# Pairing of the edge groups' segment sums in one PSUM bank, with a longer message ring and a buffer shared by h1 and z

A Trainium2 kernel in raw Bass, reviewed for correctness before it was run.

## The reference

~~~python
import numpy as np
import jax
import jax.numpy as jnp
def _softmax(x, axis=-1):
    return jax.nn.softmax(x, axis=axis)
def _gelu(x):
    return jax.nn.gelu(x, approximate=True)
def _silu(x):
    return jax.nn.silu(x)
def _sigmoid(x):
    return jax.nn.sigmoid(x)
def _layernorm(x, axis=-1, eps=1e-05):
    m = jnp.mean(x, axis=axis, keepdims=True)
    v = jnp.var(x, axis=axis, keepdims=True)
    return (x - m) / jnp.sqrt(v + eps)
def _scatter_add(tgt, idx, src, axis=0):
    return tgt.at[idx].add(src)
def _segment_sum(src, seg, n):
    return jax.ops.segment_sum(src, seg, n)
kernel_name = 'mk_gnn_resnorm_d1_gnn_r8_62d724'
def setup_inputs(seed: int=0):
    np.random.seed(seed)
    _w = jnp.asarray
    def _rec_inputs():
        import jax
        import jax.numpy as jnp
        _gk = jax.random.key(seed)
        x = -0.0003929 + 0.9999 * jax.random.normal(jax.random.fold_in(_gk, 1), (8192, 256), jnp.float32)
        src = jax.random.randint(jax.random.fold_in(_gk, 2), (131072,), 0, 8192, jnp.int32)
        dst = jax.random.randint(jax.random.fold_in(_gk, 3), (131072,), 0, 8192, jnp.int32)
        _o = jnp.argsort(dst, stable=True)
        src = src[_o]
        dst = dst[_o]
        edge_attr_64 = 8.74812e-05 + 1.00005 * jax.random.normal(jax.random.fold_in(_gk, 12), (131072, 64), jnp.float32)
        return (x, src, dst, edge_attr_64)
    x, src, dst, edge_attr_64 = _rec_inputs()
    def _L0_gnn_setup():
        import math
        import jax, jax.numpy as jnp
        import numpy as np
        N, C, E, ED, B, H = (8192, 256, 131072, 64, 256, 4)
        NPG = N // B
        BN_EPS = 1e-05
        def _bn(h, gamma, beta):
            return h * (gamma / jnp.sqrt(1.0 + BN_EPS)) + beta
        key = jax.random.key(seed)
        ks = jax.random.split(key, 16)
        g = lambda k, shape, fan: (jax.random.normal(k, shape) / np.sqrt(fan)).astype(jnp.float32)
        x = jax.random.normal(ks[0], (N, C), dtype=jnp.float32)
        edge_index = jax.random.randint(ks[1], (2, E), 0, N)
        edge_attr = jax.random.normal(ks[2], (E, ED), dtype=jnp.float32)
        batch = jnp.repeat(jnp.arange(B), NPG)
        return {'x': x, 'edge_attr': edge_attr, 'w_e': g(ks[3], (ED, C), ED), 'b_e': jnp.zeros((C,), jnp.float32), 'w1': g(ks[4], (C, C), C), 'b1': jnp.zeros((C,), jnp.float32), 'w2': g(ks[5], (C, C), C), 'b2': jnp.zeros((C,), jnp.float32), 'bn1_g': jnp.ones((C,), jnp.float32), 'bn1_b': jnp.zeros((C,), jnp.float32), 'in_w': g(ks[6], (3 * C, C), C), 'in_b': jnp.zeros((3 * C,), jnp.float32), 'out_w': g(ks[7], (C, C), C), 'out_b': jnp.zeros((C,), jnp.float32), 'bn2_g': jnp.ones((C,), jnp.float32), 'bn2_b': jnp.zeros((C,), jnp.float32), 'm_w1': g(ks[8], (C, 2 * C), C), 'm_b1': jnp.zeros((2 * C,), jnp.float32), 'm_w2': g(ks[9], (2 * C, C), 2 * C), 'm_b2': jnp.zeros((C,), jnp.float32), 'bn3_g': jnp.ones((C,), jnp.float32), 'bn3_b': jnp.zeros((C,), jnp.float32), 'edge_index': edge_index, 'batch': batch}
    _L0_gnn_all = _L0_gnn_setup()
    _L0_gnn_in = {k: v for k, v in _L0_gnn_all.items() if k in ('w_e', 'b_e', 'w1', 'b1', 'w2', 'b2', 'bn1_g', 'bn1_b', 'in_w', 'in_b', 'out_w', 'out_b', 'bn2_g', 'bn2_b', 'm_w1', 'm_b1', 'm_w2', 'm_b2', 'bn3_g', 'bn3_b')}
    del _L0_gnn_all
    return {'x': x, 'src': src, 'dst': dst, 'edge_attr_64': edge_attr_64, 'L0_gnn_w_e': _L0_gnn_in['w_e'], 'L0_gnn_b_e': _L0_gnn_in['b_e'], 'L0_gnn_w1': _L0_gnn_in['w1'], 'L0_gnn_b1': _L0_gnn_in['b1'], 'L0_gnn_w2': _L0_gnn_in['w2'], 'L0_gnn_b2': _L0_gnn_in['b2'], 'L0_gnn_bn1_g': _L0_gnn_in['bn1_g'], 'L0_gnn_bn1_b': _L0_gnn_in['bn1_b'], 'L0_gnn_in_w': _L0_gnn_in['in_w'], 'L0_gnn_in_b': _L0_gnn_in['in_b'], 'L0_gnn_out_w': _L0_gnn_in['out_w'], 'L0_gnn_out_b': _L0_gnn_in['out_b'], 'L0_gnn_bn2_g': _L0_gnn_in['bn2_g'], 'L0_gnn_bn2_b': _L0_gnn_in['bn2_b'], 'L0_gnn_m_w1': _L0_gnn_in['m_w1'], 'L0_gnn_m_b1': _L0_gnn_in['m_b1'], 'L0_gnn_m_w2': _L0_gnn_in['m_w2'], 'L0_gnn_m_b2': _L0_gnn_in['m_b2'], 'L0_gnn_bn3_g': _L0_gnn_in['bn3_g'], 'L0_gnn_bn3_b': _L0_gnn_in['bn3_b']}
def reference(x, src, dst, edge_attr_64, L0_gnn_w_e, L0_gnn_b_e, L0_gnn_w1, L0_gnn_b1, L0_gnn_w2, L0_gnn_b2, L0_gnn_bn1_g, L0_gnn_bn1_b, L0_gnn_in_w, L0_gnn_in_b, L0_gnn_out_w, L0_gnn_out_b, L0_gnn_bn2_g, L0_gnn_bn2_b, L0_gnn_m_w1, L0_gnn_m_b1, L0_gnn_m_w2, L0_gnn_m_b2, L0_gnn_bn3_g, L0_gnn_bn3_b):
    import jax
    import jax.numpy as jnp
    def _L0_gnn_ref(x, edge_attr, w_e, b_e, w1, b1, w2, b2, bn1_g, bn1_b, in_w, in_b, out_w, out_b, bn2_g, bn2_b, m_w1, m_b1, m_w2, m_b2, bn3_g, bn3_b, edge_index, batch):
        import math
        import jax, jax.numpy as jnp
        import numpy as np
        N, C, E, ED, B, H = (8192, 256, 131072, 64, 256, 4)
        NPG = N // B
        BN_EPS = 1e-05
        def _bn(h, gamma, beta):
            return h * (gamma / jnp.sqrt(1.0 + BN_EPS)) + beta
        src, dst = (edge_index[0], edge_index[1])
        ea = edge_attr @ w_e + b_e
        msg = jax.nn.relu(x[src] + ea)
        agg = jax.ops.segment_sum(msg, dst, num_segments=N)
        t = x + agg
        h_local = jax.nn.relu(t @ w1 + b1) @ w2 + b2
        h_local = _bn(h_local + x, bn1_g, bn1_b)
        hd = x.reshape(B, NPG, C)
        qkv = hd @ in_w.T + in_b
        q, k, v = jnp.split(qkv, 3, axis=-1)
        dh = C // H
        rs = lambda a: a.reshape(B, NPG, H, dh).transpose(0, 2, 1, 3)
        q, k, v = (rs(q), rs(k), rs(v))
        scores = jnp.einsum('bhqd,bhkd->bhqk', q, k) / np.sqrt(dh)
        attn = jax.nn.softmax(scores, axis=-1)
        o = jnp.einsum('bhqk,bhkd->bhqd', attn, v).transpose(0, 2, 1, 3).reshape(B, NPG, C)
        h_attn = (o @ out_w.T + out_b).reshape(N, C)
        h_attn = _bn(h_attn + x, bn2_g, bn2_b)
        out = h_local + h_attn
        out = out + (jax.nn.relu(out @ m_w1 + m_b1) @ m_w2 + m_b2)
        return _bn(out, bn3_g, bn3_b)
    edge_index = jnp.stack([src, dst])
    batch0 = jnp.zeros((8192,), jnp.int32)
    x = _layernorm(x + _L0_gnn_ref(x, edge_attr_64, L0_gnn_w_e, L0_gnn_b_e, L0_gnn_w1, L0_gnn_b1, L0_gnn_w2, L0_gnn_b2, L0_gnn_bn1_g, L0_gnn_bn1_b, L0_gnn_in_w, L0_gnn_in_b, L0_gnn_out_w, L0_gnn_out_b, L0_gnn_bn2_g, L0_gnn_bn2_b, L0_gnn_m_w1, L0_gnn_m_b1, L0_gnn_m_w2, L0_gnn_m_b2, L0_gnn_bn3_g, L0_gnn_bn3_b, edge_index, batch0), axis=-1)
    return x
_drawn_inputs = setup_inputs
def setup_inputs(seed=0):
    import zlib
    import numpy as np
    out = dict(_drawn_inputs(seed))
    spreads = {'L0_gnn_b_e': (0.0, 0.1),
     'L0_gnn_b1': (0.0, 0.724),
     'L0_gnn_b2': (0.0, 0.568),
     'L0_gnn_bn1_g': (1.0, 0.2),
     'L0_gnn_bn1_b': (0.0, 0.624),
     'L0_gnn_in_b': (0.0, 0.464),
     'L0_gnn_out_b': (0.0, 0.577),
     'L0_gnn_bn2_g': (1.0, 0.554),
     'L0_gnn_bn2_b': (0.0, 0.637),
     'L0_gnn_m_b1': (0.0, 0.8),
     'L0_gnn_m_b2': (0.0, 0.697),
     'L0_gnn_bn3_g': (1.0, 0.2),
     'L0_gnn_bn3_b': (0.0, 0.8)}
    factors = {}
    for name, (base, spread) in spreads.items():
        noise = np.random.default_rng([zlib.crc32(name.encode()), seed]).standard_normal(out[name].shape)
        drawn = base * np.exp(spread * noise) if base else spread * noise
        out[name] = jnp.asarray(drawn.astype(out[name].dtype))
    for name, factor in factors.items():
        out[name] = (out[name] * factor).astype(out[name].dtype)
    return out
~~~

## The kernel before

This version passed the check below.

Parts that the change does not touch are left out, as marked.

~~~python
from contextlib import ExitStack
import concourse.bass as bass
from concourse import mybir
fp32 = mybir.dt.float32
i32 = mybir.dt.int32
ALU = mybir.AluOpType
ACT = mybir.ActivationFunctionType
AX = mybir.AxisListType
N, C, E, ED = 8192, 256, 131072, 64
H, NPG = 4, 32
DH = C // H
CC = C // 128
P = 128
TG = 8
GE = TG * P
NG = E // GE
PG = TG // 2
NP = NG * PG
IT = 32
GI = NG // IT
TI = GI * PG // 2
ND = NP // 2
NB = N // IT
NX = 8
NM = 8
NEA = 3
AHEAD = 3
SLACK = 1
BN_SCALE = 1.0 / (1.0 + 1e-5) ** 0.5
LN_EPS = 1e-5
PER = N // NG
SUB = 2
TS = TG // SUB
W = P // SUB
FULL = 512
NJ = N // FULL
RB = FULL // P
V_INB, V_B1, V_B2, V_G1, V_A1, V_OB, V_G2, V_A2, V_MB1, V_MB2, V_G3, V_A3 = (
    0, 6, 8, 10, 12, 14, 16, 18, 20, 24, 26, 28)
NV = 30
NXT, NOT = 3, 2
SCALE_TURN, FOLD_TURN, BIAS_TURN = 9, 11, 12
HEADS = {"q": (0, 1), "k": (2, 3), "sc": (4, 6), "soft": (5, 7), "v": (8, 9), "av": (11, 13)}
HEADS_EARLY = {"q": (0, 1), "k": (2, 3), "sc": (4, 5), "soft": (5, 6), "v": (7, 8), "av": (9, 10)}
def heads_base(J):
    return max(16 * J - 12, 12 * J)
BLOCKS = [(FULL * J, FULL) for J in range(12)] + [
    (6144 + 256 * n, 256) for n in range(6)] + [(7680 + 128 * n, 128) for n in range(4)]
NODES = {"w1": (0, 1), "B": (3, 5), "z": (4, 6), "m1": (7, 8, 9, 10), "m2": (11, 13),
         "T": (14, 15), "log": (15, 16), "y": (16, 17), "xn": (8, 9), "out": (17, 18)}
NODES_256 = {"w1": (0,), "B": (1,), "z": (2,), "m1": (2, 3), "m2": (4,), "T": (5,), "log": (6,),
             "y": (7,), "xn": (2,), "out": (8,)}
FIRST_256 = {12: 213, 13: 219, 14: 225, 15: 231, 16: 237, 17: 245}
NODES_128 = {
    18: {"w1": (249,), "B": (250,), "z": (251,), "m1": (251,), "m2": (252,), "T": (253,),
         "log": (254,), "y": (255,), "xn": (249,), "out": (256,)},
    19: {"w1": (252,), "B": (253,), "z": (254,), "m1": (254,), "m2": (255,), "T": (256,),
         "log": (257,), "y": (258,), "xn": (), "out": (259,)},
    20: {"w1": (256,), "B": (257,), "z": (258,), "m1": (258,), "m2": (259,), "T": (260,),
         "log": (261,), "y": (262,), "xn": (254,), "out": (263,)},
    21: {"w1": (257,), "B": (258,), "z": (259,), "m1": (259,), "m2": (260,), "T": (261,),
         "log": (261,), "y": (262,), "xn": (), "out": (263,)},
}
LASTB = 21
SUMS = {(2 * n + 3 if n < NG - 4 else 2 * n + 2): n for n in range(NG)}
TURNS = 264
CHUNKS = {"w1": CC, "B": CC, "m1": 2 * CC, "m2": CC}
def uses(b, stage):
    w = BLOCKS[b][1]
    if stage == "T":
        return max(1, w // 256)
    return max(1, CHUNKS[stage] * w // FULL)
def before(b, stage):
    return sum(uses(n, stage) for n in range(b))
def chunks(b, stage, use):
    w = BLOCKS[b][1]
    per = CHUNKS[stage] // uses(b, stage)
    return [(per * use + n, slice(n * w, (n + 1) * w)) for n in range(per)]
def nodes_in(turn, stages):
    found = []
    for b in range(len(BLOCKS)):
        if b < 12:
            plan, base = NODES, 16 * b + 21
        elif b < 18:
            plan, base = NODES_256, FIRST_256[b]
        else:
            plan, base = NODES_128[b], 0
        found += [(b, s, n) for s in stages for n, at in enumerate(plan[s]) if base + at == turn]
    return found
def heads_in(turn, stages):
    found = []
    for J in range(NJ):
        plan = HEADS_EARLY if J < 3 else HEADS
        found += [(J, s, n) for s in stages for n, at in enumerate(plan[s])
                  if heads_base(J) + at == turn]
    return found
def covering(first, last):
    return max(b for b, (n0, w) in enumerate(BLOCKS) if n0 < last and n0 + w > first)
def stores_before(unit):
    return sum(2 if 256 * u >= 7680 else 1 for u in range(unit % 2, unit, 2))
class Kept:
    pass
def gnn_layer(nc, t, out):
    k = Kept()
    k.t, k.out = t, out
    k.sum_dram = nc.dram_tensor("sum_dram", (N, C), fp32, kind="Internal").ap()
    k.oT_dram = nc.dram_tensor("oT_dram", (IT, P, CC, NB), fp32, kind="Internal").ap()
    with ExitStack() as ctx:
        def sb(name, shape, dt=fp32):
            return ctx.enter_context(nc.sbuf_tensor(name, shape, dt))
        k.bank = [ctx.enter_context(nc.psum_tensor(f"bank{n}", [P, 512], fp32)) for n in range(8)]
        k.EA, k.G = k.bank[0:4], k.bank[4]
        k.X = k.bank[5:8]
        k.XA, k.XN, k.KB = k.X
        k.aggT = sb("aggT", [P, CC, N])
        k.ident, k.iota = sb("ident", [P, P]), sb("iota", [P, W])
        k.even, k.eps = sb("even", [P, 1]), sb("eps", [P, 1])
        k.vecT = sb("vecT", [P, NV])
# ... lines 119 to 122 left out
        k.lohi = sb("lohi", [P, 6, SUB])
        k.bad = sb("bad", [P, 1])
        k.srcs = sb("srcs", [P, NG * TG], i32)
        k.rel = sb("rel", [P, NG, TG])
        k.we = sb("we", [P, C])
        k.iwT, k.owT = sb("iwT", [P, CC, 3 * C]), sb("owT", [P, CC, C])
        k.w1, k.w2 = sb("w1", [P, CC, C]), sb("w2", [P, CC, C])
        k.m1, k.m2 = sb("m1", [P, CC, 2 * C]), sb("m2", [P, 4, C])
        k.xg = sb("xg", [P, NX, 2 * C])
        k.ea = sb("ea", [P, NEA, 4 * P])
        k.msg = sb("msg", [P, NM, 2 * C])
        k.onehot = sb("onehot", [P, 2, TG, W])
        k.agg = sb("agg", [P, C])
        k.be_rows = k.agg
        k.xT = sb("xT", [P, NXT, CC, FULL])
        k.qT = sb("qT", [P, CC, FULL])
        k.kbd = sb("kbd", [P, CC, FULL // W, 2, W])
        k.vn = k.qT[:, :, :].rearrange("p c (a n) -> p (c a) n", n=C)
        k.dif, k.probT = sb("dif", [P, RB, H, NPG]), sb("probT", [P, 2, 2 * H, P])
        k.ex = k.prob = k.dif
        k.mx, k.sm, k.rs = sb("mx", [P, 2 * H]), sb("sm", [P, 2 * H]), sb("rs", [P, 2 * H])
        k.oT = sb("oT", [P, NOT, CC, FULL])
        k.h1, k.o = sb("h1", [P, CC, FULL]), sb("o", [P, CC, FULL])
        k.z, k.h2 = sb("z", [P, CC, FULL]), sb("h2", [P, 4, FULL])
        k.xn = sb("xn", [P, 2, 2, C])
        k.y = k.xn
        k.dst_g = k.h2[:, 0:2, :].rearrange("p c n -> p (c n)").bitcast(i32)
        k.dst_p = k.oT[:, 0, :, :].rearrange("p c (g t) -> p (c g) t", t=TG).bitcast(i32)
        k.gammas = k.xn[:, :, :, :].rearrange("p a b c -> p (a b) c")[:, 0:3, :]
        k.stats, k.mv = sb("stats", [P, 2, 2, 6]), sb("mv", [P, 2, 2, 2])
        k.logv, k.root = sb("logv", [P, 2, 2]), sb("root", [P, 2, 2])
        k.rstd, k.fix = sb("rstd", [P, 2]), sb("fix", [P, 2])
        program(nc, k)
def program(nc, k):
    t, EA, G, KB = k.t, k.EA, k.G, k.KB
    aggT, ident, vecT, s12 = k.aggT, k.ident, k.vecT, k.s12
    xg, ea, msg, onehot = k.xg, k.ea, k.msg, k.onehot
    with ExitStack() as ctx:
        def sem(name):
            return ctx.enter_context(nc.semaphore(name))
        s_src, s_src2, s_dstg, s_dstp = (sem(f"s_{n}_loaded") for n in (
            "src", "src_rest", "dst_groups", "dst_tiles"))
        s_we, s_vec, s_in, s_ow, s_w1, s_w2, s_m1, s_m2, s_gam = (
            sem(f"s_{n}_loaded") for n in ("we", "vectors", "in_w", "out_w", "w1", "w2",
                                           "m1", "m2", "gammas"))
        s_ber, s_kbd = sem("s_be_rows_loaded"), sem("s_kbd_cleared")
        s_ident, s_set, s_own = sem("s_ident"), sem("s_banks_set"), sem("s_setup_chain")
# ... lines 170 to 214 left out
        def _(sp):
# ... lines 216 to 219 left out
            def load_xT(J):
                if J >= NXT:
                    last = covering((J - NXT) * FULL, (J - NXT + 1) * FULL)
                    sp.wait_ge(s_o, before(last + 1, "B"))
                for two in range(2):
                    sp.dma_start(k.xT[:, J % NXT, :, two * NB:(two + 1) * NB],
# ... lines 226 to 240 left out
            for turn in range(TURNS):
# ... lines 242 to 255 left out
                for b, stage, use in nodes_in(turn, ("out", "xn")):
                    unit, sub = rows(b, use)
                    if stage == "out":
                        row = BLOCKS[b][0] + use * 256
                        count = (sub.stop - sub.start) * P
                        sp.wait_ge(s_y, before(b, "T") + use + 1)
                        sp.dma_start(k.out[row:row + count, :].rearrange("(b p) c -> p b c", p=P),
                                     k.y[:, unit % 2, sub, :]).then_inc(s_out[unit % 2], 16)
                    else:
                        if unit < 2:
# ... lines 266 to 281 left out
        def _(pool):
            nc.gpsimd.memset(ident[:, :], 0.0).then_inc(s_ident, 1)
            pool.wait_ge(s_ident, 1)
            nc.gpsimd.affine_select(out=ident[:, :], in_=ident[:, :], compare_op=ALU.not_equal,
# ... lines 286 to 291 left out
            for q in range(NP):
                if q == 0:
                    pool.wait_ge(s_src, 16)
                if q == 8 * PG:
                    pool.wait_ge(s_src2, 16)
                if q >= NX and q % 2 == 0:
                    pool.wait_ge(s_seed, q - NX + 2)
                for n in range(2):
                    at = 2 * q + n
                    pool.indirect_dma_start(
                        xg[:, q % NX, n * C:(n + 1) * C], None,
                        t["x"],
                        bass.IndirectOffsetOnAxis(k.srcs[:, at:at + 1], 0)
                    ).then_inc(s_xg[q % NX], 16)
            with pool.If(pool.value_load(k.bad_i[0:1, 0:1], min_val=0, max_val=1) > 0):
# ... lines 307 to 309 left out
        def _(act):
            nc.scalar.preload_act_table_set("natural_log_exp_and_others")
            act.dma_start(k.be_rows[:, :], t["be_rows"]).then_inc(s_ber, 16)
            act.dma_start(k.we[:, :], t["we"]).then_inc(s_we, 16)
            act.dma_start(vecT[:, :], t["vec"]).then_inc(s_vec, 16)
            act.dma_start(k.iwT[:, :, :], t["in_w"]).then_inc(s_in, 16)
            act.dma_start(k.gammas[:, :, :], t["gammas"]).then_inc(s_gam, 16)
            act.dma_start(k.owT[:, :, :], t["out_w"]).then_inc(s_ow, 16)
            act.dma_start(k.w1[:, :, :], t["w1"]).then_inc(s_w1, 16)
            act.dma_start(k.w2[:, :, :], t["w2"]).then_inc(s_w2, 16)
            act.dma_start(k.m1[:, :, :], t["m1"]).then_inc(s_m1, 16)
            act.dma_start(k.m2[:, :, :], t["m2"]).then_inc(s_m2, 16)
            def message(q):
                act.wait_ge(s_prod, q // 2 + 1)
                nc.scalar.activation(msg[:, q % NM, :], EA[q % 4][:, :], ACT.Relu
                                     ).then_inc(s_msg, 1)
            def copy_agg(n):
                act.wait_ge(s_seg, n + 1)
                nc.scalar.copy(k.agg[:, :], G[:, 0:C]).then_inc(s_agg, 1)
            def attention(J, stage, n):
                X = k.XA
                if stage == "q":
                    if J == 0 and n == 0:
                        act.wait_ge(s_vec, 16)
                    act.wait_ge(s_qk, 4 * J + n + 1)
                    nc.scalar.activation(k.qT[:, n, :], X[:, :], ACT.Identity,
                                         bias=vecT[:, V_INB + n:V_INB + n + 1]).then_inc(s_qkc, 1)
                if stage == "k":
                    if J == 0 and n == 0:
                        act.wait_ge(s_kbd, 1)
                    act.wait_ge(s_qk, 4 * J + 2 + n + 1)
                    for h in range(2):
                        of = slice(h * DH, (h + 1) * DH)
                        ins = nc.scalar.activation(
                            k.kbd[of, n, :, h, :], X[of, :].rearrange("p (r n) -> p r n", n=W),
                            ACT.Identity, bias=vecT[of, V_INB + 2 + n:V_INB + 3 + n])
                    ins.then_inc(s_qkc, 1)
                if stage == "soft":
# ... lines 348 to 351 left out
                if stage == "v":
                    act.wait_ge(s_v, 2 * J + n + 1)
                    nc.scalar.copy(k.vn[:, 2 * n:2 * n + 2, :].rearrange("p b c -> p (b c)"),
                                   X[:, :]).then_inc(s_vc, 1)
                if stage == "av":
                    act.wait_ge(s_av, 2 * J + n + 1)
                    if J >= NOT and n == 0:
                        act.wait_ge(s_ost[J % NOT], 32 * (J // NOT))
                    nc.scalar.copy(k.oT[:, J % NOT, :, n * NB:(n + 1) * NB],
                                   X[:, :].rearrange("p (c n) -> p c n", c=CC)).then_inc(s_oc, 1)
            def node(b, stage, use):
                at = cols(b)
                if stage == "w1":
                    act.wait_ge(s_p1, before(b, "w1") + use + 1)
                    for c, of in chunks(b, "w1", use):
                        ins = nc.scalar.activation(k.h1[:, c, at], bank(b, "w1")[:, of], ACT.Relu,
                                                   bias=vecT[:, V_B1 + c:V_B1 + c + 1])
                    ins.then_inc(s_h1, 1)
                if stage == "z":
                    act.wait_ge(s_o, before(b, "B") + use + 1)
                    if b == 0 and use == 0:
                        act.wait_ge(s_bias, 1)
                    for c, _ in chunks(b, "B", use):
                        ins = nc.scalar.activation(k.z[:, c, at], k.o[:, c, at], ACT.Identity,
                                                   bias=k.c3[:, c:c + 1], scale=s12[:, 4 + c:5 + c])
                    ins.then_inc(s_z, 1)
                if stage == "m1":
                    act.wait_ge(s_p3, before(b, "m1") + use + 1)
                    for c, of in chunks(b, "m1", use):
                        ins = nc.scalar.activation(k.h2[:, c, at], bank(b, "m1")[:, of], ACT.Relu,
                                                   bias=k.mb1[:, c:c + 1])
                    ins.then_inc(s_h2, 1)
                if stage == "log":
                    v = before(b, "T") + use
                    _, sub = rows(b, use)
                    act.wait_ge(s_mv, v + 1)
                    nc.scalar.activation(k.logv[:, v % 2, sub], k.mv[:, v % 2, sub, 1], ACT.Ln,
                                         bias=k.eps[:, 0:1]).then_inc(s_log, 1)
                    act.wait_ge(s_log, v + 1)
                    nc.scalar.activation(k.root[:, v % 2, sub], k.logv[:, v % 2, sub], ACT.Exp,
                                         scale=-0.5).then_inc(s_root, 1)
            for turn in range(TURNS):
                for q in (2 * turn, 2 * turn + 1):
                    if q < NP:
                        message(q)
                if turn in SUMS:
                    copy_agg(SUMS[turn])
                for J, stage, n in heads_in(turn, ("q", "k", "soft", "v", "av")):
                    attention(J, stage, n)
                for b, stage, use in nodes_in(turn, ("z", "w1", "m1", "log")):
                    node(b, stage, use)
            with act.If(act.value_load(k.bad_i[0:1, 0:1], min_val=0, max_val=1) > 0):
                act.wait_ge(s_go, 1)
                general_scalar(nc, k, g, act)
        @block.vector
        def _(dve):
            made, soft = [0], [0]
            def step_of(ins):
                ins.then_inc(s_own, 1)
# ... lines 411 to 418 left out
            X = k.XN
# ... lines 420 to 422 left out
            dve.wait_ge(s_ber, 16)
            step_of(nc.vector.tensor_copy(KB[:, 0:C], k.be_rows[:, :]))
            dve.wait_ge(s_dstg, 16)
            by_sub = k.dst_g[:, :].rearrange("p (s e) -> p s e", s=SUB)
# ... lines 427 to 515 left out
                ).then_inc(s_seed, 1)
            def make_onehot(n):
                if n >= 2:
                    dve.wait_ge(s_seg, n - 1)
                nc.vector.tensor_tensor(
                    onehot[:, n % 2, :, :],
                    KB[:, C:C + W].unsqueeze(1).to_broadcast([P, TG, W]),
                    k.rel[:, n, :].unsqueeze(2).to_broadcast([P, TG, W]),
                    ALU.is_equal).then_inc(s_oh, 1)
            def add_agg(n):
                at = [nc.vector.value_load(k.base_i[0:1, sub, n:n + 1], min_val=0, max_val=N - W)
                      for sub in range(SUB)]
                dve.wait_ge(s_aggT, n + 1)
                if n:
                    dve.wait_ge(s_added, n)
                if n == 0:
                    for m in range(AHEAD - 1):
                        dve.wait_ge(s_pre[m], 16)
                block = n // GI + AHEAD - 1
                if n % GI == 0 and block < IT:
                    dve.wait_ge(s_pre[block % 2], 16 * (block // 2 + 1))
                sums = G[:, 0:C].rearrange("p (c n) -> p c n", n=P)
                for sub in range(SUB):
                    if sub:
                        dve.wait_ge(s_half, n + 1)
                    window = aggT[:, :, bass.ds(at[sub], W)]
                    nc.vector.tensor_tensor(window, sums[:, :, sub * W:(sub + 1) * W], window,
                                            ALU.add).then_inc(s_added if sub else s_half, 1)
            def attention(J, stage, n):
                quarter = [slice(m * NPG, (m + 1) * NPG) for m in range(P // NPG)]
                scores = k.XA[:, :].rearrange("p (a n) -> p a n", n=W)
                dif = k.dif[:, 2 * n:2 * n + 2, :, :].rearrange("p r h n -> p (r h) n")
                if stage == "sc":
                    dve.wait_ge(s_sc, 2 * J + n + 1)
                    for m, g in enumerate(quarter):
                        own = slice(m % 2 * NPG, m % 2 * NPG + NPG)
                        ins = nc.vector.tensor_reduce(k.mx[g, :], scores[g, :, own], AX.X, ALU.max)
                    soft_of(ins)
                    dve.wait_ge(s_soft, soft[0])
                    for m, g in enumerate(quarter):
                        own = slice(m % 2 * NPG, m % 2 * NPG + NPG)
                        ins = nc.vector.tensor_tensor(
                            dif[g, :, :], scores[g, :, own],
# ... lines 559 to 576 left out
            def node(b, stage, use):
                at = cols(b)
                J, of_slab = part(b)
                if stage == "B":
                    dve.wait_ge(s_p2, before(b, "B") + use + 1)
                    for c, of in chunks(b, "B", use):
                        ins = nc.vector.scalar_tensor_tensor(
                            k.o[:, c, at], k.xT[:, J % NXT, c, of_slab], s12[:, 6 + c:7 + c],
                            bank(b, "B")[:, of], ALU.mult, ALU.add)
                    ins.then_inc(s_o, 1)
                if stage == "m2":
                    dve.wait_ge(s_p4, before(b, "m2") + use + 1)
                    if use == 0:
                        dve.wait_ge(s_z, before(b + 1, "B"))
                    for c, of in chunks(b, "m2", use):
                        ins = nc.vector.tensor_tensor(k.z[:, c, at], bank(b, "m2")[:, of],
# ... lines 593 to 613 left out
                if stage == "y":
                    root, fix, rstd = k.root[:, v % 2, sub], k.fix[:, sub], k.rstd[:, sub]
                    dve.wait_ge(s_root, v + 1)
                    nc.vector.scalar_tensor_tensor(fix, root, -0.5, root, ALU.mult, ALU.mult
# ... lines 618 to 625 left out
                    for n in range(count):
                        m = sub.start + n
                        ins = nc.vector.tensor_scalar(row[:, n, :], row[:, n, :], mv[:, n, 0:1],
                                                      k.rstd[:, m:m + 1], ALU.subtract, ALU.mult)
                    ins.then_inc(s_y, 1)
            seed(0)
            seed(1)
            make_onehot(0)
            for turn in range(TURNS):
                for q in (2 * turn + 2, 2 * turn + 3):
                    if q < NP:
                        seed(q)
                if turn == 0:
                    nc.vector.memset(k.kbd[0:DH, :, :, 1, :], 0.0)
                    nc.vector.memset(k.kbd[DH:P, :, :, 0, :], 0.0).then_inc(s_kbd, 1)
                if turn == 1:
                    step_of(nc.vector.memset(k.probT[:, :, :, :], 0.0))
                    settle()
                if turn - 1 in SUMS:
                    add_agg(SUMS[turn - 1])
                if turn % 2 == 1 and 1 <= turn // 2 < NG:
                    make_onehot(turn // 2)
                weights(turn)
                for J, stage, n in heads_in(turn, ("sc", "soft")):
                    attention(J, stage, n)
                for b, stage, use in nodes_in(turn, ("B", "m2", "T", "y")):
                    node(b, stage, use)
            with dve.If(dve.value_load(k.bad_i[0:1, 0:1], min_val=0, max_val=1) > 0):
                dve.wait_ge(s_go, 1)
                general_vector(nc, k, g, dve)
        @block.tensor
        def _(pe):
            def product(to, blocks, stationary, moving, start=True, stop=True, skip=False):
                for c in range(blocks):
                    ins = nc.tensor.matmul(to, stationary(c), moving(c),
                                           start=start and c == 0, stop=stop and c == blocks - 1,
                                           skip_group_check=skip)
                return ins
            X = k.XN
            pe.wait_ge(s_ident, 2)
            for b in EA:
                for n in range(4):
                    ins = nc.tensor.matmul(b[:, n * P:(n + 1) * P], ident[:, :], ident[:, :],
                                           start=n == 0, stop=n == 3, skip_group_check=True)
            ins.then_inc(s_set, 1)
            pe.wait_ge(s_base, 1)
            for n, row in enumerate((k.lohi[:, 2, 0:1], k.lohi[:, 2, 1:2], k.lohi[:, 0, 0:1])):
                ins = nc.tensor.transpose(X[:, n * P:(n + 1) * P], row.to_broadcast([P, P]),
                                          ident[:, :])
            ins.then_inc(s_baseT, 1)
            pe.wait_ge(s_we, 16)
            def products(d):
# ... lines 678 to 681 left out
                for two in range(2):
                    for pair in range(2):
                        rows = slice(pair * ED, (pair + 1) * ED)
                        at = (2 * h + two) * P
                        ins = nc.tensor.matmul(EA[(2 * d + pair) % 4][:, two * C:(two + 1) * C],
                                               ea[rows, n % NEA, at:at + P], k.we[rows, :],
                                               start=False, stop=True,
                                               skip_group_check=True)
                ins.then_inc(s_prod, 1)
            def sum_group(n):
                pe.wait_ge(s_msg, PG * (n + 1))
                pe.wait_ge(s_oh, n + 1)
                if n:
                    pe.wait_ge(s_added, n)
                for tile in range(TS):
                    for sub in range(SUB):
                        at = sub * TS + tile
                        q, two = PG * n + at // 2, at % 2
                        ins = nc.tensor.matmul(G[sub * W:(sub + 1) * W, 0:C],
                                               onehot[:, n % 2, at, :],
                                               msg[:, q % NM, two * C:(two + 1) * C],
                                               start=tile == 0, stop=tile == TS - 1)
                ins.then_inc(s_seg, 1)
            def transpose_agg(n):
                pe.wait_ge(s_agg, n + 1)
                for c in range(CC):
                    ins = nc.tensor.transpose(G[:, c * P:(c + 1) * P],
                                              k.agg[:, c * P:(c + 1) * P], ident[:, :])
                ins.then_inc(s_aggT, 1)
            def weights(turn):
                if turn == FOLD_TURN:
                    pe.wait_ge(s_scaled, 1)
                    pe.wait_ge(s_vec, 16)
                    pe.wait_ge(s_spread, 1)
                    for b in range(CC):
                        ins = product(X[:, b:b + 1], CC,
                                      lambda c: k.owT[:, c, b * P:(b + 1) * P],
                                      lambda c: vecT[:, V_INB + 4 + c:V_INB + 5 + c])
                    ins.then_inc(s_fold, 1)
                if turn == BIAS_TURN:
                    pe.wait_ge(s_c0, 1)
                    pe.wait_ge(s_m1, 16)
                    for b in range(4):
                        ins = product(X[:, 4 + b:5 + b], CC,
                                      lambda c: k.m1[:, c, b * P:(b + 1) * P],
                                      lambda c: k.c0[:, c:c + 1])
                    ins.then_inc(s_mc, 1)
            def attention(J, stage, n):
                xT, XA = k.xT[:, J % NXT, :, :], k.XA
                if stage in ("q", "k"):
                    m = n if stage == "q" else 2 + n
                    if m == 0:
                        if J == 0:
                            pe.wait_ge(s_in, 16)
                        else:
                            pe.wait_ge(s_oc, 2 * J)
                        pe.wait_ge(s_xT[J % NXT], 32 * (J // NXT + 1))
                    else:
                        pe.wait_ge(s_qkc, 4 * J + m)
                    product(XA[:, :], CC, lambda c: k.iwT[:, c, m * P:(m + 1) * P],
# ... lines 742 to 783 left out
            def node(b, stage, use):
# ... lines 785 to 787 left out
                if stage == "w1":
                    if use:
                        pe.wait_ge(s_h1, before(b, "w1") + use)
                    else:
                        if b == 0:
                            pe.wait_ge(s_w1, 16)
                            pe.wait_ge(s_bias, 1)
                        elif b < 18:
                            pe.wait_ge(s_r, before(b, "T"))
                        elif b == 18:
                            pe.wait_ge(s_oc, 2 * NJ)
                        elif b < LASTB:
                            pe.wait_ge(s_r, before(b - 1, "T"))
                        pe.wait_ge(s_added, min((n0 + w) // PER + SLACK, NG))
                    for c, of in chunks(b, "w1", use):
                        ins = product(to[:, of], CC, lambda a: k.w1[:, a, c * P:(c + 1) * P],
                                      lambda a: aggT[:, a, n0:n0 + w])
                    ins.then_inc(s_p1, 1)
                if stage == "B":
                    early = b == LASTB
                    if use:
                        pe.wait_ge(s_o, before(b, "B") + use)
                    else:
                        pe.wait_ge(s_oc, (n0 + w + NB - 1) // NB)
# ... lines 812 to 816 left out
                    if not use:
                        pe.wait_ge(s_h1, before(b + 1, "w1"))
                    for c, of in chunks(b, "B", use):
                        if not early:
# ... lines 821 to 825 left out
                if stage == "m1":
                    if use:
                        pe.wait_ge(s_h2, before(b, "m1") + use)
                    else:
                        pe.wait_ge(s_o, before(b + 1, "B"))
                    for c, of in chunks(b, "m1", use):
                        ins = product(to[:, of], CC, lambda a: k.m1[:, a, c * P:(c + 1) * P],
                                      lambda a: k.o[:, a, at])
                    ins.then_inc(s_p3, 1)
                if stage == "m2":
                    if use:
                        pe.wait_ge(s_yT, before(b, "m2") + use)
                    else:
                        pe.wait_ge(s_h2, before(b + 1, "m1"))
                    for c, of in chunks(b, "m2", use):
                        ins = product(to[:, of], 4, lambda a: k.m2[:, a, c * P:(c + 1) * P],
                                      lambda a: k.h2[:, a, at])
                    ins.then_inc(s_p4, 1)
                if stage == "T":
                    if use:
                        pe.wait_ge(s_r, before(b, "T") + use)
                    else:
                        pe.wait_ge(s_yT, before(b + 1, "m2"))
                    for n in range(min(w, 256) // P):
                        row = at.start + use * 256 + n * P
                        for c in range(CC):
                            ins = nc.tensor.transpose(to[:, n * C + c * P:n * C + (c + 1) * P],
                                                      k.z[:, c, row:row + P], ident[:, :])
                    ins.then_inc(s_t, 1)
            for turn in range(TURNS):
                if turn < ND:
                    products(turn)
                if turn - 1 in SUMS:
                    transpose_agg(SUMS[turn - 1])
                if turn in SUMS:
                    sum_group(SUMS[turn])
                weights(turn)
                for J, stage, n in heads_in(turn, ("q", "k", "sc", "v", "av")):
                    attention(J, stage, n)
                for b, stage, use in nodes_in(turn, ("T", "m2", "m1", "B", "w1")):
                    node(b, stage, use)
            with pe.If(pe.value_load(k.bad_i[0:1, 0:1], min_val=0, max_val=1) > 0):
                pe.wait_ge(s_go, 1)
                general_tensor(nc, k, g, pe)
class General:
    TILES, BLOCKS = E // P, N // P
    def __init__(self, sem):
        self.init, self.load, self.x, self.rows, self.store = (sem(n) for n in (
# ... lines 874 to 878 left out
        self.turn, self.block, self.blockT, self.placed, self.wl = (sem(n) for n in (
            "s_general_turn", "s_block_loaded", "s_block_transposed", "s_block_placed",
            "s_we_rows"))
        self.nl, self.p1, self.h1, self.p2, self.o, self.z = (sem(n) for n in (
            "s_g_loaded", "s_g_w1", "s_g_h1", "s_g_w2", "s_g_out", "s_g_z"))
        self.p3, self.h2, self.p4, self.norm, self.y, self.out = (sem(n) for n in (
            "s_g_m1", "s_g_h2", "s_g_m2", "s_g_norm", "s_g_y", "s_g_stored"))
        self.log, self.root = sem("s_g_log"), sem("s_g_root")
# ... lines 887 to 897 left out
def general_sync(nc, k, g, sp):
# ... lines 899 to 904 left out
    sp.dma_start(b.we[0:ED, :], t["we"][0:ED, :]).then_inc(g.we, 16)
    sp.dma_start(b.we[ED:ED + 1, :], t["be_rows"][0:1, :]).then_inc(g.we, 16)
    with sp.Fori(0, g.TILES) as n:
        sp.wait_ge(g.free, n + 1)
# ... lines 909 to 952 left out
def general_scalar(nc, k, g, act):
    b, X = General.buffers(k), k.X
    with act.Fori(0, g.TILES) as n:
        act.wait_ge(g.T, n + 1)
        nc.scalar.copy(b.featT[0:ED, :], k.bank[0][0:ED, 0:P]).then_inc(g.featT, 1)
    with act.Fori(0, IT) as j:
        act.wait_ge(g.p1, j + 1)
        for c in range(CC):
            ins = nc.scalar.activation(k.h1[:, c, 0:NB], X[2][:, c * NB:(c + 1) * NB], ACT.Relu,
                                       bias=k.vecT[:, V_B1 + c:V_B1 + c + 1])
        ins.then_inc(g.h1, 1)
        act.wait_ge(g.o, j + 1)
        for c in range(CC):
# ... lines 966 to 969 left out
        for c in range(4):
            ins = nc.scalar.activation(k.h2[:, c, 0:NB], X[c // 2][:, c % 2 * NB:(c % 2 + 1) * NB],
                                       ACT.Relu, bias=k.mb1[:, c:c + 1])
        ins.then_inc(g.h2, 1)
        act.wait_ge(g.norm, 6 * j + 3)
        nc.scalar.activation(k.logv[:, 0, :], k.mv[:, 0, :, 1], ACT.Ln, bias=k.eps[:, 0:1]
# ... lines 976 to 1053 left out
def general_tensor(nc, k, g, pe):
# ... lines 1055 to 1057 left out
    with pe.Fori(0, g.TILES) as n:
        pe.wait_ge(g.dst, n + 1)
        nc.tensor.transpose(bank[1][:, 0:P], b.dst_f.to_broadcast([P, P]), ident[:, :])
        nc.tensor.transpose(bank[0][0:ED, 0:P], b.feat, ident[:, :]).then_inc(g.T, 1)
        pe.wait_ge(g.featT, n + 1)
        nc.tensor.matmul(bank[2][:, 0:C], b.featT, b.we, start=True, stop=True
                         ).then_inc(g.prod, 1)
        pe.wait_ge(g.msg, 2 * n + 2)
        nc.tensor.matmul(bank[3][:, 0:C], b.same, b.msg, start=True, stop=True).then_inc(g.sum, 1)
    with pe.Fori(0, g.BLOCKS) as n:
        pe.wait_ge(g.block, 16 * n + 16)
# ... lines 1069 to 1079 left out
    with pe.Fori(0, IT) as j:
# ... lines 1081 to 1086 left out
        ins.then_inc(g.p1, 1)
        pe.wait_ge(g.h1, j + 1)
        pe.sem_inc(g.turn, 1)
        for n in range(CC):
# ... lines 1091 to 1101 left out
        ins.then_inc(g.p3, 1)
        pe.wait_ge(g.h2, j + 1)
        pe.wait_ge(g.z, j + 1)
        pe.sem_inc(g.turn, 1)
# ... lines 1106 to 1113 left out
def kernel(**inputs):
# ... lines 1115 to 1142 left out
    for name, a in laid.items():
        a = np.ascontiguousarray(a)
        arrays[f"in_{name}_dram"] = a
        t[name] = nc.dram_tensor(f"in_{name}_dram", a.shape, _mybir.dt.from_np(a.dtype),
                                 kind="ExternalInput").ap()
    out = nc.dram_tensor("out_0_dram", (N, C), fp32, kind="ExternalOutput").ap()
# ... lines 1149 to 1152 left out
~~~

## The change

The change sums two groups of edges at a time: odd groups use the left half of bank G and even groups the right half. One ScalarE copy of 512 columns then serves both groups, and the transposes and window adds follow two turns later. The last seven groups stay single so that the tail of the node blocks is not delayed. The message ring grows to ten slots to cover the longer wait, paid for by letting `z` live in `h1` and moving the `z` stage after both `B` uses.

~~~diff
--- before.py
+++ after.py
@@ -21,9 +21,9 @@
 TI = GI * PG // 2
 ND = NP // 2
 NB = N // IT
 NX = 8
-NM = 8
+NM = 10
 NEA = 3
 AHEAD = 3
 SLACK = 1
 BN_SCALE = 1.0 / (1.0 + 1e-5) ** 0.5
@@ -45,9 +45,9 @@
 def heads_base(J):
     return max(16 * J - 12, 12 * J)
 BLOCKS = [(FULL * J, FULL) for J in range(12)] + [
     (6144 + 256 * n, 256) for n in range(6)] + [(7680 + 128 * n, 128) for n in range(4)]
-NODES = {"w1": (0, 1), "B": (3, 5), "z": (4, 6), "m1": (7, 8, 9, 10), "m2": (11, 13),
+NODES = {"w1": (0, 1), "B": (3, 5), "z": (6, 7), "m1": (7, 8, 9, 10), "m2": (11, 13),
          "T": (14, 15), "log": (15, 16), "y": (16, 17), "xn": (8, 9), "out": (17, 18)}
 NODES_256 = {"w1": (0,), "B": (1,), "z": (2,), "m1": (2, 3), "m2": (4,), "T": (5,), "log": (6,),
              "y": (7,), "xn": (2,), "out": (8,)}
 FIRST_256 = {12: 213, 13: 219, 14: 225, 15: 231, 16: 237, 17: 245}
@@ -61,9 +61,19 @@
     21: {"w1": (257,), "B": (258,), "z": (259,), "m1": (259,), "m2": (260,), "T": (261,),
          "log": (261,), "y": (262,), "xn": (), "out": (263,)},
 }
 LASTB = 21
-SUMS = {(2 * n + 3 if n < NG - 4 else 2 * n + 2): n for n in range(NG)}
+PAIRS = 61
+SINGLES = {245: 121, 247: 122, 249: 123, 250: 124, 252: 125, 254: 126, 256: 127}
+def summed(turn):
+    if turn in SINGLES:
+        return (SINGLES[turn],)
+    m = turn // 4
+    if turn % 4 == 2 and m < PAIRS:
+        return (2 * m - 1, 2 * m) if m else (0,)
+    return ()
+def added(turn):
+    return summed(turn - 1) if turn - 1 in SINGLES else summed(turn - 2) if turn % 4 == 0 and turn else ()
 TURNS = 264
 CHUNKS = {"w1": CC, "B": CC, "m1": 2 * CC, "m2": CC}
 def uses(b, stage):
     w = BLOCKS[b][1]
@@ -97,8 +107,12 @@
 def covering(first, last):
     return max(b for b, (n0, w) in enumerate(BLOCKS) if n0 < last and n0 + w > first)
 def stores_before(unit):
     return sum(2 if 256 * u >= 7680 else 1 for u in range(unit % 2, unit, 2))
+def half(n):
+    return slice(0, C) if n % 2 else slice(C, 2 * C)
+def copies(n):
+    return (n + 1) // 2 + 1 if n < 2 * PAIRS - 1 else PAIRS + n - (2 * PAIRS - 1) + 1
 class Kept:
     pass
 def gnn_layer(nc, t, out):
     k = Kept()
@@ -131,10 +145,10 @@
         k.xg = sb("xg", [P, NX, 2 * C])
         k.ea = sb("ea", [P, NEA, 4 * P])
         k.msg = sb("msg", [P, NM, 2 * C])
         k.onehot = sb("onehot", [P, 2, TG, W])
-        k.agg = sb("agg", [P, C])
-        k.be_rows = k.agg
+        k.agg = sb("agg", [P, 2 * C])
+        k.be_rows = k.agg[:, 0:C]
         k.xT = sb("xT", [P, NXT, CC, FULL])
         k.qT = sb("qT", [P, CC, FULL])
         k.kbd = sb("kbd", [P, CC, FULL // W, 2, W])
         k.vn = k.qT[:, :, :].rearrange("p c (a n) -> p (c a) n", n=C)
@@ -142,9 +156,9 @@
         k.ex = k.prob = k.dif
         k.mx, k.sm, k.rs = sb("mx", [P, 2 * H]), sb("sm", [P, 2 * H]), sb("rs", [P, 2 * H])
         k.oT = sb("oT", [P, NOT, CC, FULL])
         k.h1, k.o = sb("h1", [P, CC, FULL]), sb("o", [P, CC, FULL])
-        k.z, k.h2 = sb("z", [P, CC, FULL]), sb("h2", [P, 4, FULL])
+        k.z, k.h2 = k.h1, sb("h2", [P, 4, FULL])
         k.xn = sb("xn", [P, 2, 2, C])
         k.y = k.xn
         k.dst_g = k.h2[:, 0:2, :].rearrange("p c n -> p (c n)").bitcast(i32)
         k.dst_p = k.oT[:, 0, :, :].rearrange("p c (g t) -> p (c g) t", t=TG).bitcast(i32)
@@ -322,11 +336,12 @@
             def message(q):
                 act.wait_ge(s_prod, q // 2 + 1)
                 nc.scalar.activation(msg[:, q % NM, :], EA[q % 4][:, :], ACT.Relu
                                      ).then_inc(s_msg, 1)
-            def copy_agg(n):
-                act.wait_ge(s_seg, n + 1)
-                nc.scalar.copy(k.agg[:, :], G[:, 0:C]).then_inc(s_agg, 1)
+            def copy_agg(groups):
+                of = slice(0, 2 * C) if len(groups) == 2 else half(groups[0])
+                act.wait_ge(s_seg, groups[-1] + 1)
+                nc.scalar.copy(k.agg[:, of], G[:, of]).then_inc(s_agg, 1)
             def attention(J, stage, n):
                 X = k.XA
                 if stage == "q":
                     if J == 0 and n == 0:
@@ -367,9 +382,9 @@
                         ins = nc.scalar.activation(k.h1[:, c, at], bank(b, "w1")[:, of], ACT.Relu,
                                                    bias=vecT[:, V_B1 + c:V_B1 + c + 1])
                     ins.then_inc(s_h1, 1)
                 if stage == "z":
-                    act.wait_ge(s_o, before(b, "B") + use + 1)
+                    act.wait_ge(s_o, before(b + 1, "B"))
                     if b == 0 and use == 0:
                         act.wait_ge(s_bias, 1)
                     for c, _ in chunks(b, "B", use):
                         ins = nc.scalar.activation(k.z[:, c, at], k.o[:, c, at], ACT.Identity,
@@ -393,10 +408,10 @@
             for turn in range(TURNS):
                 for q in (2 * turn, 2 * turn + 1):
                     if q < NP:
                         message(q)
-                if turn in SUMS:
-                    copy_agg(SUMS[turn])
+                if summed(turn):
+                    copy_agg(summed(turn))
                 for J, stage, n in heads_in(turn, ("q", "k", "soft", "v", "av")):
                     attention(J, stage, n)
                 for b, stage, use in nodes_in(turn, ("z", "w1", "m1", "log")):
                     node(b, stage, use)
@@ -524,18 +539,18 @@
                     ALU.is_equal).then_inc(s_oh, 1)
             def add_agg(n):
                 at = [nc.vector.value_load(k.base_i[0:1, sub, n:n + 1], min_val=0, max_val=N - W)
                       for sub in range(SUB)]
-                dve.wait_ge(s_aggT, n + 1)
+                dve.wait_ge(s_aggT, n + 2 if n % 2 and n < 2 * PAIRS - 1 else n + 1)
                 if n:
                     dve.wait_ge(s_added, n)
                 if n == 0:
                     for m in range(AHEAD - 1):
                         dve.wait_ge(s_pre[m], 16)
                 block = n // GI + AHEAD - 1
                 if n % GI == 0 and block < IT:
                     dve.wait_ge(s_pre[block % 2], 16 * (block // 2 + 1))
-                sums = G[:, 0:C].rearrange("p (c n) -> p c n", n=P)
+                sums = G[:, half(n)].rearrange("p (c n) -> p c n", n=P)
                 for sub in range(SUB):
                     if sub:
                         dve.wait_ge(s_half, n + 1)
                     window = aggT[:, :, bass.ds(at[sub], W)]
@@ -640,10 +655,10 @@
                     nc.vector.memset(k.kbd[DH:P, :, :, 0, :], 0.0).then_inc(s_kbd, 1)
                 if turn == 1:
                     step_of(nc.vector.memset(k.probT[:, :, :, :], 0.0))
                     settle()
-                if turn - 1 in SUMS:
-                    add_agg(SUMS[turn - 1])
+                for n in added(turn):
+                    add_agg(n)
                 if turn % 2 == 1 and 1 <= turn // 2 < NG:
                     make_onehot(turn // 2)
                 weights(turn)
                 for J, stage, n in heads_in(turn, ("sc", "soft")):
@@ -690,24 +705,24 @@
                 ins.then_inc(s_prod, 1)
             def sum_group(n):
                 pe.wait_ge(s_msg, PG * (n + 1))
                 pe.wait_ge(s_oh, n + 1)
-                if n:
+                if n % 2 or n > 2 * PAIRS - 2:
                     pe.wait_ge(s_added, n)
                 for tile in range(TS):
                     for sub in range(SUB):
                         at = sub * TS + tile
                         q, two = PG * n + at // 2, at % 2
-                        ins = nc.tensor.matmul(G[sub * W:(sub + 1) * W, 0:C],
+                        ins = nc.tensor.matmul(G[sub * W:(sub + 1) * W, half(n)],
                                                onehot[:, n % 2, at, :],
                                                msg[:, q % NM, two * C:(two + 1) * C],
                                                start=tile == 0, stop=tile == TS - 1)
                 ins.then_inc(s_seg, 1)
             def transpose_agg(n):
-                pe.wait_ge(s_agg, n + 1)
+                pe.wait_ge(s_agg, copies(n))
                 for c in range(CC):
-                    ins = nc.tensor.transpose(G[:, c * P:(c + 1) * P],
-                                              k.agg[:, c * P:(c + 1) * P], ident[:, :])
+                    at = slice(half(n).start + c * P, half(n).start + (c + 1) * P)
+                    ins = nc.tensor.transpose(G[:, at], k.agg[:, at], ident[:, :])
                 ins.then_inc(s_aggT, 1)
             def weights(turn):
                 if turn == FOLD_TURN:
                     pe.wait_ge(s_scaled, 1)
@@ -854,12 +869,12 @@
                     ins.then_inc(s_t, 1)
             for turn in range(TURNS):
                 if turn < ND:
                     products(turn)
-                if turn - 1 in SUMS:
-                    transpose_agg(SUMS[turn - 1])
-                if turn in SUMS:
-                    sum_group(SUMS[turn])
+                for n in added(turn):
+                    transpose_agg(n)
+                for n in summed(turn):
+                    sum_group(n)
                 weights(turn)
                 for J, stage, n in heads_in(turn, ("q", "k", "sc", "v", "av")):
                     attention(J, stage, n)
                 for b, stage, use in nodes_in(turn, ("T", "m2", "m1", "B", "w1")):
~~~

## The check

The check is the build for the chip, then a run in the instruction-level simulator with its race detector on. The run must end, and the outputs must be finite and agree with the reference within bounds. The ways it can end:

A. it passes
B. a data race: two accesses to the same memory (SBUF, PSUM or DRAM) that nothing orders, a PSUM bank conflict among them
C. a semaphore race: a wait that different increments can meet, or an increment or clear that is not ordered with a wait and can change what the wait sees
D. deadlock or hang: instructions wait on each other for ever, whether the build finds the cycle, the simulator stops, or the run times out
E. NaN or inf turns up in an output or on the way
F. wrong values: finite, but they differ from the reference by more than the check allows
G. a read of memory that was never written or still holds another tile's data, or an access out of bounds
H. the build refuses the kernel: no space, an operand or instruction that the hardware rules do not allow, or a check of the builder such as low-precision accumulation
I. the chip stops the program with an error

## The review, before the run

**Message ring, `NM = 10`.** Pair m covers q = 8m-4 to 8m+3 and is summed at PE turn 4m+2. Slot 8m-4 is rewritten by message 8m+6 at ACT turn 4m+3, behind `act.wait_ge(s_prod, q // 2 + 1)`. That means products(4m+3), which follow the sums in PE order. The singles hold too: q=484 is summed at 245 and its slot reused at 247. Safe.

**One-hot slots.** `make_onehot(2m+1)` at DVE turn 4m+3 waits `s_seg >= 2m`, which sum_group(2m-1) gives at PE turn 4m+2. Safe, without a cycle.

**Bank G in the pair phase.**
- `copies(2m-1) = copies(2m) = m+1` matches the copies made, and `copies(121) = 62` is right.
- An odd add waits `n + 2`, so both transposes are finished before VectorE reads the bank.
- sum_group(2m-1) waits `s_added >= 2m-1`, so the previous pair is consumed.
- The second group's start flag clears written-bits but not data, and the first group is already complete.

**w1 against s_added.** Block b needs 8b+9 groups. Group 8b+8 is added at turn 16b+20, one turn before w1. In the tail, block 17 needs 121 (turn 244), block 18 needs 123 (turn 248) and block 19 needs 125 (turn 251). No deadlock.

**z in h1.** `act.wait_ge(s_o, before(b + 1, "B"))` puts the write after both B products have read h1. For blocks 1 to 17 the next h1 write follows PE's `s_r` wait. Block 18 has no such wait, so its h1 write at turn 249 depends on `cols(17)` and `cols(18)` being disjoint. `cols` is not shown, so this stays a smaller doubt.

**Space.** Message ring +4 KiB, agg +1 KiB, z -4 KiB. The visible tensors come to about 204 KiB per partition, under roughly 208. The left-out ones look small.

**The single phase: least trust.** `added` reads `summed(turn - 1) if turn - 1 in SINGLES else summed(turn - 2) if turn % 4 == 0 and turn else ()`. The second branch is meant for pairs, but `summed` also answers for singles.
- Turn 251: 250 is in SINGLES, so the result is (124,).
- Turn 252: 251 is not in SINGLES and 252 % 4 == 0, so `summed(250)` gives (124,) again.
- Turn 255 gives (126,), and turn 256 gives `summed(254)` = (126,) again.
- Turn 248 escapes because 247 is in SINGLES. Turn 260 gives ().

PE and VectorE both loop over `added(turn)`, so groups 124 and 126 are each transposed and added twice.

At PE turn 252, the second `transpose_agg(124)` waits only for `s_agg >= copies(124)` = 65, which is already met. It rewrites `G[:, C:2C]` while the first `add_agg(124)` on VectorE may still be reading it.

Nothing between orders the two. The PE's m1 of block 18 waits for an `s_o` from VectorE turn 250. The seeds that products(252) consume are made at the start of VectorE turn 251, before that turn's add. The wait on `s_added` in sum_group(125) comes only after the repeated transposes. This is an unordered PE write and VectorE read of one bank. The Trainium skill's PSUM page says such a bank and quadrant collision is a hardware error.

The counts then run one ahead:
- `s_aggT` reaches 126 on the repeat, so add_agg(125), which waits for 126, can read G before group 125 is transposed.
- The repeated add_agg(124) waits only `s_added >= 124`, so its read of the aggT window is not ordered after the first add's write.
- The repeat lifts `s_added` to 126. Later sums, and w1 of blocks 20 and 21, can start one group early.

If nothing stopped the run, the windows of groups 124 and 126 would be counted twice and the values would be wrong. The extra increments only satisfy waits early, so they cannot hang the kernel. Each of these semaphores has a single incrementing engine. The race detector should speak first.

Chances: A 2%, B 88%, C 2%, D 2%, E 0.5%, F 3%, G 1%, H 1%, I 0.5%.

Forecast: B

## The result

The version failed with a data race.

~~~text
PsumBankConflict: PSUM bank conflict (core 0): PE WRITE(bank4) and the earlier DVE READ(bank4) both use PSUM bank 4, partitions 0-31, and nothing orders them: the earlier instruction is DVE instruction #1768 and engine PE is only synchronized with DVE instructions through #1767. Two engines may not access one 2048-byte PSUM bank within the same 32-partition quadrant at the same time, reads included and whether or not their bytes overlap (here partitions 0-127 on DVE and 0-127 on PE): the bank is one single-ported RAM per partition and the hardware does not arbitrate. On trn2 the NEFF runs to completion and NRT reports TRAINIUM_NC_ERROR_TYPE_PSUM_COLLISION (NRT_EXEC_COMPLETED_WITH_ERR, code 1004), a colliding read can return corrupted data and a colliding Activation or DVE write is mostly dropped; measured for every pairing of a PE write, an Activation read or write and a DVE read or write in one block, clean across quadrants and across banks. Order the two with a semaphore wait, or put them on different banks. (neuron-cc's scheduler fences such pairs, in a pass concourse does not run; Tile serializes the accesses to each PSUM bank.)
Prior Instruction I-13208 : DVE TensorTensor out=[dt.float32@aggT_set:R[DVE_tmp_13211][[16384, 128], [8192, 2], [1, 64]]] in=[dt.float32@bank4_set+256:[[512, 128], [128, 2], [1, 64]], dt.float32@aggT_set:R[DVE_tmp_13211][[16384, 128], [8192, 2], [1, 64]]] op=AluOpType.add  update:S[s_first_half_added]++1
Current Instruction I-18589 :  PE Matmult wait:S[s_agg_copied]>=65 out=[dt.float32@bank4_set+256:[[512, 128], [1, 128]]] in=[dt.float32@ident_set:[[128, 128], [1, 128]], dt.float32@agg_set+256:[[512, 128], [1, 128]]] start_tensor_calc=True stop_tensor_calc=True is_transpose=True tile_size=(128, 128) tile_position=(0, 0) 
~~~

## The repair

A later version passed the same check. Against the failing version:

~~~diff
--- before.py
+++ after.py
@@ -66,19 +66,19 @@
 SINGLES = {245: 121, 247: 122, 249: 123, 250: 124, 252: 125, 254: 126, 256: 127}
 def summed(turn):
     if turn in SINGLES:
         return (SINGLES[turn],)
     m = turn // 4
     if turn % 4 == 2 and m < PAIRS:
         return (2 * m - 1, 2 * m) if m else (0,)
     return ()
 def added(turn):
-    return summed(turn - 1) if turn - 1 in SINGLES else summed(turn - 2) if turn % 4 == 0 and turn else ()
+    return summed(turn - 1) if turn - 1 in SINGLES else summed(turn - 2) if turn % 4 == 0 and 0 < turn <= 4 * PAIRS else ()
 TURNS = 264
 CHUNKS = {"w1": CC, "B": CC, "m1": 2 * CC, "m2": CC}
 def uses(b, stage):
     w = BLOCKS[b][1]
     if stage == "T":
         return max(1, w // 256)
     return max(1, CHUNKS[stage] * w // FULL)
 def before(b, stage):
     return sum(uses(n, stage) for n in range(b))
~~~

## Why

The fault is in `added`, which tells PE and VectorE which groups to transpose and add on a given turn:

`return summed(turn - 1) if turn - 1 in SINGLES else summed(turn - 2) if turn % 4 == 0 and turn else ()`

The second branch is meant for pairs, which are added two turns after they are summed. It has no upper bound, and `summed` also answers for turns listed in `SINGLES`. Two turns of the single phase satisfy both the divisibility test and the lookup:

- Turn 251 gives `summed(250)` = (124,), because 250 is in `SINGLES`. Turn 252 gives (124,) again, because 251 is not in `SINGLES` and 252 is a multiple of 4.
- Turn 255 gives `summed(254)` = (126,), and turn 256 gives (126,) again in the same way.

The tool message identifies group 124. The PE instruction carries `wait:S[s_agg_copied]>=65`, and `copies(124)` = 61 + 124 - 121 + 1 = 65, a value no other group has. Its output and input start at `bank4_set+256` and `agg_set+256`, which is `half(124)`, the right half. The VectorE instruction reads `bank4_set+256` and updates `s_first_half_added`, so it is the first of the two window adds.

It must be the repeated transpose that collides. Before the first `transpose_agg(124)`, `sum_group(124)` waits for `s_added` to reach 124, so every earlier add has finished. The first `add_agg(124)` starts after that first transpose. One turn later PE calls `transpose_agg(124)` again. Its wait for 65 is already met, and the next wait on `s_added`, in `sum_group(125)`, comes after it in PE order. PE therefore writes bank 4 with nothing holding it behind the VectorE read.

The repair bounds the branch: `if turn % 4 == 0 and 0 < turn <= 4 * PAIRS else ()`. With `PAIRS = 61` the last pair, groups 119 and 120, is summed at turn 242 and added at 244 = 4 * 61, so no pair is lost. Turns 252 and 256 now give an empty tuple. Turn 248 is unaffected, since 247 is in `SINGLES` and the first branch answers. Every group from 0 to 127 now appears once.

This cures the fault, because the duplicate calls disappear on both engines. An extra wait before the repeated transpose could have ordered the two accesses, but group 124 would still have been added twice (not run).

The repair changes only this line. The ten-slot message ring, `z` in `h1`, the wider `agg` and the new waits stay as they were, and the later version passed with them.

The evidence leaves some things open. The run stopped at the repeat of group 124, so the repeat of group 126 and the wrong sums are read from the code and not run. The opening lines of `products`, where its waits would stand, are left out, so which PE wait covers VectorE up to #1767 is not shown.

## On a chip

Yes, it would do harm. The Trainium skill's PSUM page says that two engines on one bank and quadrant at once raise an error and that the colliding reader mostly gets wrong data; whether the two accesses overlap in time on a chip is not shown. By the code, groups 124 and 126 would be added twice even without an overlap, so the sums would be wrong (not run).

## The review in hindsight

The review was right in letter, cause and place. The deciding step was evaluating the new turn functions with actual numbers in the phase where two schedules meet: "Turn 252: 251 is not in SINGLES and 252 % 4 == 0, so `summed(250)` gives (124,) again." It then took the repeated call to its wait value, 65, which is the value in the tool message, and checked which PE waits lay between the first add and the second transpose.

It also ranked the outcomes soundly. Double counting makes the values wrong, but the unordered access to bank 4 comes earlier, so the race is what the check reports first.

One step of this argument rested on lines left out. That the seeds made before the add are all that `products(252)` waits for could not be read in full. The message, with PE synchronized only up to the instruction before the add, fits that reading. The small doubt about block 18 writing `h1` while `z` lives there was closed by the later version, which passed with that sharing unchanged.

## What to carry to other kernels

When a lookup table of turns is replaced by functions with several branches, list their output over all turns, especially around the switch from one phase to the next, and check that each work item appears exactly once. A bound on the producer's branch, here `m < PAIRS`, does not protect a consumer's branch when the function it calls also answers for another phase.

An operation that runs twice with the same wait values, on semaphores that nothing lowers in between, finds its "at least" waits already met, so those waits do not order it after the first run's consumer. Check each such wait for what happens if the caller comes round again, and remove the repeat, because a further wait would leave the item counted twice.
